# A change to a kernel

A Trainium2 kernel in raw Bass. Each change is traced through the code before it is run; then its result is given, and at the end why.

## The inputs

The reference program's inputs, by name, type and shape:

~~~text
L0_attn_x: float32 [8, 512, 128]
L0_ffn_gate_weight: float32 [64, 128]
L0_ffn_e_bias: float32 [64]
L0_ffn_w1: float32 [64, 64, 128]
L0_ffn_w2: float32 [64, 128, 64]
L0_ffn_w3: float32 [64, 64, 128]
L0_ffn_shared_gate: float32 [128, 128]
L0_ffn_shared_up: float32 [128, 128]
L0_ffn_shared_down: float32 [128, 128]
~~~

## The kernel

This version passes the check below. Parts that the changes do not touch are left out, as marked.

~~~python
from contextlib import ExitStack
import concourse.bass as bass
from concourse import mybir
ALU = mybir.AluOpType
ACT = mybir.ActivationFunctionType
AX = mybir.AxisListType
F32 = mybir.dt.float32
BF16 = mybir.dt.bfloat16
I32 = mybir.dt.int32
U32 = mybir.dt.uint32
P = 128
BATCHES, TOKENS, DIM = 8, 512, 128
HEADS = 16
HD = DIM // HEADS
TILES = TOKENS // P
# ... lines 16 to 20 left out
EXPERTS, TOP, GROUPS, TOP_GROUPS = 64, 8, 8, 4
# ... lines 22 to 24 left out
FF = 64
SCALE = 2.5
NORM_EPS = 1e-5
ALL_TOKENS = BATCHES * TOKENS
REC = DIM + EXPERTS + 1
W_COL, TOK_COL = DIM, DIM + EXPERTS
SUMS = 4
ACC_ROWS = ALL_TOKENS + CAP
# ... lines 33 to 47 stand in the diff
PHASES = {"prologue": PREP_JOBS, "first": PREP_JOBS, "mid": list(SLOT_OF), "last": POST_JOBS, "epilogue": POST_JOBS}
RUNS = {"prologue": 1, "first": 1, "mid": BATCHES - 2, "last": 1, "epilogue": 1}
PREP_STEPS = ["high", "rest", "middle", "low", "square", "norms", "largest",
# ... lines 51 to 62 stand in the diff
    with ExitStack() as ctx:
        def sb(name, shape, dt=F32):
            return ctx.enter_context(nc.sbuf_tensor(name, shape, dt))
        def psum(name, shape, dt=F32):
            return ctx.enter_context(nc.psum_tensor(name, shape, dt))
        def sem(name):
            return ctx.enter_context(nc.semaphore(name))
        records = nc.dram_tensor("records", (SLOTS, REC), F32, kind="Internal").ap()
        sums = [nc.dram_tensor(f"sums{j}", (ACC_ROWS, DIM), F32, kind="Internal").ap() for j in range(SUMS)]
# ... lines 72 to 80 left out
        token = sb("token", [P, TILES])
# ... lines 82 to 88 left out
        w2n = sb("w2n", [P, EXPERTS, FF])
        X = sb("X", [P, BATCHES * TILES * DIM])
        V = sb("V", [P, TILES, HEADS, VCOLS])
        centred = sb("centred", [P, 3, TILES * DIM])
# ... lines 93 to 96 left out
        slow_flag = sb("slow_flag", [P, BATCHES], I32)
        neg_small = sb("neg_small", [P, 1])
        shift = sb("shift", [P, BATCHES])
        AK = sb("AK", [P, TILES, HEADS, HEAD_ROWS], BF16)
        AQ = sb("AQ", [P, TILES, HEADS, HEAD_ROWS], BF16)
        LR = sb("LR", [P, HEADS // 2, 2, TOKENS], BF16)
        E = sb("E", [P, 2, QUAD, 2, TOKENS])
        OT = sb("OT", [P, TOKENS])
        rden = sb("rden", [P, TILES, QUAD])
        O = sb("O", [P, TILES, DIM])
# ... lines 107 to 111 left out
        rstd0 = sb("rstd0", [P, TILES])
# ... lines 113 to 115 left out
        x1 = sb("x1", [P, TILES, DIM])
        x1T = sb("x1T", [P, TOKENS])
        eg = sb("eg", [P, TOKENS])
        sg = sb("sg", [P, TOKENS])
        hT = sb("hT", [P, TOKENS])
        el = sb("el", [P, TILES * EXPERTS])
        scores = sb("scores", [P, TILES * EXPERTS])
        sfc = sb("sfc", [P, TILES * EXPERTS])
        hi4 = sb("hi4", [P, 32, 4])
        lo4 = sb("lo4", [P, 32, 4])
        hi2 = sb("hi2", [P, 32, 2])
        t2 = sb("t2", [P, 32, 2])
        u2 = sb("u2", [P, 32, 2])
        lo2 = sb("lo2", [P, 32, 2])
        hi1 = sb("hi1", [P, 32])
        t1 = sb("t1", [P, 32])
        u1 = sb("u1", [P, 32])
# ... lines 133 to 141 left out
        mask = sb("mask", [P, TILES * EXPERTS])
        mask_b = sb("mask_b", [P, TILES, EXPERTS], BF16)
        wsel = sb("wsel", [P, TILES * EXPERTS])
        wsum = sb("wsum", [P, TILES])
        count = sb("count", [P, EXPERTS])
        pos = sb("pos", [P, TILES * EXPERTS])
# ... lines 148 to 151 left out
        rec = sb("rec", [P, TILES, REC])
# ... lines 153 to 157 left out
        eh = X[:, 4 * GROUP_OF * REC:4 * GROUP_OF * REC + 2 * GROUP_OF * FF].rearrange(
            "p (s i f) -> p s i f", s=2, i=GROUP_OF)
        xeT = free_f32[:, 0:2 * GROUP_OF * CAP].rearrange("p (s c) -> p s c", s=2)
        h = free_f32[:, 8 * CAP:8 * CAP + 8 * FF].rearrange("p (s f) -> p s f", s=2)
        ehT = free_f32[:, 8 * CAP + 8 * FF:12 * CAP + 8 * FF].rearrange("p (s c) -> p s c", s=2)
        ye = centred[:, 0:2, :].rearrange("p s (i d) -> p s i d", i=GROUP_OF)
        weight = sb("weight", [P, 4, GROUP_OF])
        number = sb("number", [P, 4, GROUP_OF])
        target = sb("target", [P, 2, GROUP_OF], U32)
        last_y = [O, x1]
# ... lines 168 to 174 left out
        S = psum("S", [P, 4, 512])
        PV = [psum(f"PV{o}", [P, 512]) for o in range(2)]
        M = [psum(f"M{o}", [P, 512]) for o in range(2)]
        Mb = [m[:, :].bitcast(BF16) for m in M]
# ... lines 179 to 183 left out
        small_ready = sem("small_ready")
# ... lines 185 to 187 left out
        written = [sem(f"written{o}") for o in range(2)]
        read = [sem(f"read{o}") for o in range(2)]
# ... lines 190 to 200 left out
        row_scored = sem("row_scored")
        row_read = sem("row_read")
        row_parts = sem("row_parts")
        post = sem("post")
# ... lines 205 to 210 stand in the diff
        x_turned = sem("x_turned")
        x_copied = sem("x_copied")
# ... lines 213 to 218 stand in the diff
        weighted = sem("weighted")
        taken = sem("taken")
        added = [sem(f"added{j}") for j in range(SUMS)]
        parts_loaded = [sem(f"parts_loaded{j}") for j in range(2)]
# ... lines 223 to 228 left out
        def wait(eng, s, value):
            if isinstance(value, int):
                if value > 0:
                    eng.wait_ge(s, value)
            else:
                eng.wait_ge(s, value)
                eng.sem_inc(carrier, 1)
        def jobs_before(phase, b, bank):
            n = 0
            for name, jobs in PHASES.items():
                here = sum(BANK[j] == bank for j in jobs)
# ... lines 240 to 242 left out
        def job(phase, b, name):
            bank = BANK[name]
            here = [j for j in PHASES[phase] if BANK[j] == bank]
            return bank, jobs_before(phase, b, bank) + here.index(name)
        epilogue_end = [jobs_before("epilogue", 0, o) + sum(BANK[j] == o for j in POST_JOBS) for o in range(2)]
        def prep_at(q, step):
            return q * len(PREP_STEPS) + PREP_STEPS.index(step) + 1
        def post_at(p, step):
            return p * len(POST_STEPS) + POST_STEPS.index(step) + 1
        def act_post_at(p, step):
            return p * len(ACT_POST_STEPS) + ACT_POST_STEPS.index(step) + 1
# ... lines 254 to 257 left out
        def tokens_of(t, q, i=0, n=TILES):
            return t[:, bass.ds(q * TILES * DIM + i * DIM, n * DIM)]
        def iterations(eng, body):
            body("first", 0)
            with eng.Fori(1, BATCHES - 1) as b:
# ... lines 263 to 266 left out
        def _(sp):
# ... lines 268 to 280 left out
            sp.wait_ge(small_ready, 3)
# ... lines 282 to 287 left out
            sp.dma_start(w13[0:FF, :, :], w1.rearrange("e f h -> f e h")).then_inc(weights_loaded, 16)
            sp.dma_start(w13[FF:P, :, :], w3.rearrange("e f h -> f e h")).then_inc(weights_loaded, 16)
            sp.dma_start(w2n[:, :, :], w2.rearrange("e h f -> h e f")).then_inc(weights_loaded, 16)
            sp.wait_ge(scattered, 16 * BATCHES * TILES * TOP)
# ... lines 292 to 305 left out
            for j in range(SUMS):
                sp.wait_ge(added[j], 16 * STEPS)
# ... lines 308 to 320 left out
            with sp.Fori(0, BATCHES // 2 - 1) as r:
# ... lines 322 to 324 left out
            for u in range(2):
                store(BATCHES - 2 + u, u)
            for u in range(2):
                sp.wait_ge(stored[u], 16 * BATCHES // 2)
        @block.gpsimd
        def _(pool):
            def fill(t, value):
                nc.gpsimd.memset(t, value).then_inc(setup, 1)
            fill(mean_w[:, :], 1.0 / TOKENS)
# ... lines 334 to 344 left out
            fill(blank[:, 0:TOK_COL], 0.0)
# ... lines 346 to 356 left out
            nc.gpsimd.memset(AK[:, :, :, ROWS:ROWS + PARTS], 1.0).then_inc(constants, 1)
            def reduce_all(q):
                wait(pool, prep, prep_at(q, "largest"))
# ... lines 360 to 365 stand in the diff
                        pool.indirect_dma_start(
                            records, bass.IndirectOffsetOnAxis(ap=index[:, i * TOP + k:i * TOP + k + 1], axis=0),
                            rec[:, i, :], None, bounds_check=SLOTS - 1, oob_is_err=False).then_inc(scattered, 16)
                wait(pool, scattered, 16 * TILES * TOP * (p + 1))
                pool.sem_inc(record_free, 1)
            def batch(phase, b):
                if phase != "last":
                    reduce_all(b + 1)
                if phase != "first":
# ... lines 375 to 380 stand in the diff
            pool.wait_ge(dram_blank, 16 * SUMS)
            def add_rows(s, u):
                wait(pool, weighted, s + 1)
                for j in range(SUMS):
                    if not isinstance(s, int) or s >= 1:
                        wait(pool, added[j], 16 * s)
                    pool.indirect_dma_start(
                        sums[j], bass.IndirectOffsetOnAxis(ap=target[:, u, j:j + 1], axis=0),
                        ye[:, u, j, :], None, bounds_check=ACC_ROWS - 1, oob_is_err=True,
                        compute_op=ALU.add).then_inc(added[j], 16)
            for s in range(2):
                add_rows(s, s)
            with pool.Fori(1, STEPS // 2) as r:
# ... lines 394 to 396 left out
        def _(pe):
            def begin(phase, b, name):
                bank, n = job(phase, b, name)
                wait(pe, read[bank], n)
                return bank
            def mean(phase, b, q):
                wait(pe, x_loaded, 16 * (q + 1))
                m = begin(phase, b, "mean")
                for i in range(TILES):
                    mm = pe.matmul(M[m][:, 0:DIM], mean_w[:, :], tokens_of(X, q, i, 1), start=i == 0, stop=i == TILES - 1)
                mm.then_inc(written[m], 1)
            def turn(phase, b, q, j):
# ... lines 409 to 411 left out
                for side, A in enumerate((AK, AQ)):
                    for i in range(TILES):
                        mm = pe.transpose(Mb[m][:, side * TOKENS + i * P:side * TOKENS + (i + 1) * P],
                                          A[:, i, 2 * j:2 * j + 2, :].rearrange("p a c -> p (a c)"), ident_b[:, :])
                mm.then_inc(written[m], 1)
            def xt(phase, b, p):
                wait(pe, post, post_at(p, "x1_3"))
                m = begin(phase, b, "xt")
                for i in range(TILES):
                    mm = pe.transpose(M[m][:, i * P:(i + 1) * P], x1[:, i, :], ident[:, :])
                mm.then_inc(written[m], 1)
            def xt_copied(phase, b):
                bank, n = job(phase, b, "xt")
                wait(pe, read[bank], n + 1)
            def gate(phase, b, p):
                xt_copied(phase, b)
                m = begin(phase, b, "gate")
                pe.matmul(M[m][:, :], small_T[:, 1, :], x1T[:, :], start=True, stop=True).then_inc(written[m], 1)
            def logits(phase, b, p):
# ... lines 431 to 434 left out
                mm.then_inc(written[m], 1)
            def up(phase, b, p):
                m = begin(phase, b, "up")
                pe.matmul(M[m][:, :], small_T[:, 2, :], x1T[:, :], start=True, stop=True).then_inc(written[m], 1)
            def down(phase, b, p):
                bank, n = job(phase, b, "up")
                wait(pe, read[bank], n + 1)
# ... lines 442 to 445 left out
                mm.then_inc(written[m], 1)
            def positions(phase, b, p):
                wait(pe, post, post_at(p, "maskb"))
# ... lines 449 to 454 left out
                mm.then_inc(written[m], 1)
            def totals(phase, b, p):
# ... lines 457 to 459 left out
                mm.then_inc(written[m], 1)
# ... lines 461 to 497 left out
            def row_maxima(b):
# ... lines 499 to 519 left out
                with pe.Else():
                    pe.sem_inc(row_scored, 24)
            def batch(phase, b):
                for o in range(2):
                    wait(pe, read[o], jobs_before(phase, b, o))
                wait(pe, prep, prep_at(b, "shift"))
                row_maxima(b)
                for slot in range(SLOTS_PER_BATCH):
# ... lines 528 to 532 left out
                    if slot == 0 and phase != "first":
                        turn_quad(b - 1, QUADS - 1)
                    if slot in (6, 10, 14):
                        turn_quad(b, (slot - 6) // 4)
                    for name, at in SLOT_OF.items():
                        if at == slot and name in PHASES[phase]:
# ... lines 539 to 542 left out
            mean("prologue", 0, 0)
# ... lines 544 to 551 left out
            pe.wait_ge(small_ready, 5)
            iterations(pe, batch)
            turn_quad(BATCHES - 1, QUADS - 1)
            for name in POST_JOBS:
                run_job("epilogue", BATCHES, name)
            pe.wait_ge(weights_loaded, 16 * 3)
            for n in range(WEIGHT_JOBS):
                bank = n % 2
                pe.wait_ge(read[bank], epilogue_end[bank] + n // 2)
                for i in range(4):
# ... lines 562 to 566 left out
                    mm = pe.transpose(M[bank][:, i * P:(i + 1) * P], src, ident[:, :])
                mm.then_inc(written[bank], 1)
            def turn_x(s, u):
                if not isinstance(s, int) or s >= 2:
                    wait(pe, x_copied, s - 1)
                wait(pe, slots_loaded, 16 * (s + 1))
                for i in range(GROUP_OF):
                    mm = pe.transpose(S[:, u % 2, i * CAP:(i + 1) * CAP], slots_in[:, u % 4, i * REC:i * REC + DIM],
                                      ident[:, :])
# ... lines 576 to 582 stand in the diff
                                   w13_flat[:, bass.ds((GROUP_OF * s + i) * P, P)], start=True, stop=True)
                mm.then_inc(up_done, 1)
# ... lines 585 to 591 stand in the diff
            def down_step(s, u):
                wait(pe, h_copied, s + 1)
                for r in range(2):
                    mm = pe.matmul(M[u % 2][:, 2 * r * DIM:(2 * r + 2) * DIM], ehT[:, u % 2, r * CAP:(r + 1) * CAP],
                                   w2bd_flat[:, bass.ds((2 * s + r) * 2 * DIM, 2 * DIM)], start=True, stop=True)
# ... lines 597 to 599 left out
            for o in range(2):
                pe.wait_ge(read[o], epilogue_end[o] + WEIGHT_JOBS // 2)
            pe.wait_ge(pv_read, QUADS * BATCHES)
            pe.wait_ge(exp_done, CHUNKS * BATCHES)
            def step(s, u):
                whole = not isinstance(s, int)
                if whole or s < STEPS:
                    turn_x(s, u)
                if whole or 0 <= s - 1 < STEPS:
                    up_step(s - 1, u - 1)
                if whole or 0 <= s - 2 < STEPS:
                    turn_h(s - 2, u - 2)
                if whole or 0 <= s - 3 < STEPS:
                    if whole or s - 3 >= 2:
                        wait(pe, weighted, s - 4)
                    down_step(s - 3, u - 3)
            for s in range(8):
                step(s, s)
            with pe.Fori(2, STEPS // 4) as r:
                for u in range(4):
                    step(4 * r + u, u + 4)
            for s in range(STEPS, STEPS + 3):
                step(s, s)
        @block.scalar
        def _(act):
            def norm_start(p):
                wait(act, post, post_at(p, "moments3"))
# ... lines 627 to 632 stand in the diff
                nc.scalar.activation(eg[:, :], M[bank][:, :], ACT.Exp, scale=-1.0).then_inc(act_post, 1)
            def exp_logits(phase, b, p):
                bank, n = job(phase, b, "logits")
                wait(act, written[bank], n + 1)
                nc.scalar.activation(el[:, :], M[bank][:, 0:TILES * EXPERTS], ACT.Exp, scale=-1.0
                                     ).then_inc(read[bank], 1)
            def copy_quad(b, g):
# ... lines 640 to 642 left out
                nc.scalar.copy(OT[:, :], PV[g % 2][:, :]).then_inc(quad_copied, 1)
            def batch(phase, b):
                wait(act, prep, prep_at(b, "shift"))
                for slot in range(SLOTS_PER_BATCH):
                    u = slot // 2
                    for i in range(2 * (slot % 2), 2 * (slot % 2) + 2):
# ... lines 649 to 651 left out
                        wait(act, scored, b * CHUNKS + n + 1)
                        nc.scalar.activation(E[:, u % 2, i, :, :], S[:, 2 * (n % 2):2 * (n % 2) + 2, :], ACT.Exp,
                                             bias=shift[:, bass.ds(b, 1)]).then_inc(exp_done, 1)
                        if slot == 0 and i == 0 and phase != "first":
# ... lines 656 to 661 stand in the diff
                        nc.scalar.copy(V[:, :, :, 0:HD],
                                       tokens_of(X, b).rearrange("p (i h d) -> p i h d", i=TILES, h=HEADS)
                                       ).then_inc(v_built, 1)
# ... lines 665 to 682 stand in the diff
                    nc.scalar.copy(w13[:, 4 * n:4 * n + 4, :], M[1][:, :].rearrange("p (a c) -> p a c", a=4)
                                   ).then_inc(read[1], 1)
                else:
                    r = 4 * (n - EXPERTS // 4)
                    act.wait_ge(w2_cleared, 1)
                    src = M[1][:, :].rearrange("p (a c) -> p a c", a=4)
                    nc.scalar.copy(w2bd[0:FF, r:r + 4, 0:DIM], src[0:FF, :, :])
                    nc.scalar.copy(w2bd[FF:P, r:r + 4, DIM:2 * DIM], src[FF:P, :, :]).then_inc(read[1], 1)
            def copy_x(s, u):
                wait(act, x_turned, s + 1)
                if not isinstance(s, int) or s >= 2:
                    wait(act, up_done, s - 1)
                nc.scalar.copy(xeT[:, u % 2, :], S[:, u % 2, :]).then_inc(x_copied, 1)
# ... lines 696 to 710 stand in the diff
                for u in range(2):
                    step(2 * r + u, u + 2)
            step(STEPS, STEPS)
            def last_norm(q, u):
                wait(act, summed, sum_at(q, "moments3"))
                nc.scalar.activation(last_log[:, u, :], last_moments[:, u, :, 1], ACT.Ln, bias=eps[:, :]).then_inc(act_fin, 1)
                wait(act, act_fin, 2 * q + 1)
                nc.scalar.activation(last_rstd0[:, u, :], last_log[:, u, :], ACT.Exp, scale=-0.5).then_inc(act_fin, 1)
            with act.Fori(0, BATCHES // 2) as r:
# ... lines 720 to 722 left out
        def _(dve):
            v = nc.vector
            def refine(step, after, ready, moments, rstd0, rstd):
                step("veps", v.tensor_scalar(veps[:, :], moments[:, :, 1], NORM_EPS, None, ALU.add))
                ready()
                step("r2", v.tensor_tensor(r2[:, :], rstd0, rstd0, ALU.mult))
# ... lines 729 to 731 left out
                step("corr", v.tensor_scalar(r2[:, :], r2[:, :], -0.5, 1.5, ALU.mult, ALU.add))
                after("corr")
                step("rstd", v.tensor_tensor(rstd, r2[:, :], rstd0, ALU.mult))
# ... lines 735 to 741 left out
            def leave(b, g):
                src = PV[g % 2][:, :].rearrange("p (i h c) -> p i h c", i=TILES, h=QUAD)
                wait(dve, quad_turned, QUADS * b + g + 1)
                wait(dve, pv_read, QUADS * b + g)
                v.reciprocal(rden[:, :, :], src[:, :, :, HD]).then_inc(pv_recip, 1)
                wait(dve, pv_recip, QUADS * b + g + 1)
                dst = O[:, :, g * QUAD * HD:(g + 1) * QUAD * HD].rearrange("p i (h d) -> p i h d", h=QUAD)
                v.tensor_tensor(dst, src[:, :, :, 0:HD], rden[:, :, :].unsqueeze(3).to_broadcast([P, TILES, QUAD, HD]),
                                ALU.mult).then_inc(pv_read, 1)
            def row_maxima(b):
                flag = dve.value_load(slow_flag[0:1, bass.ds(b, 1)], min_val=0, max_val=1)
                with dve.If(flag > 0):
                    for hd in range(HEADS):
                        wait(dve, row_scored, b * 24 + hd + 1)
                        v.tensor_reduce(row_max[:, hd, :], S[:, :, :], AX.X, ALU.max, negate=True).then_inc(row_read, 1)
# ... lines 757 to 768 left out
                    for q in range(HEADS // 2):
                        wait(dve, row_scored, b * 24 + HEADS + q + 1)
                        v.tensor_copy(LR[:, q, 1, :], Sb[:, 0:TOKENS]).then_inc(row_read, 1)
                    v.memset(AQ[:, :, :, ROWS:ROWS + PARTS], 0.0).then_inc(row_parts, 1)
                with dve.Else():
                    dve.sem_inc(row_read, 24)
                    dve.sem_inc(row_parts, 6)
            def operand(A, lo, hi):
                return A[:, :, :, lo:hi].rearrange("p i h c -> p (i h) c")
            def prep_parts(phase, b, q, step, after):
                bank, n = job(phase, b, "mean")
                wait(dve, written[bank], n + 1)
                wait(dve, x_loaded, 16 * (q + 1))
                v.tensor_tensor(xc[:, :].rearrange("p (i d) -> p i d", i=TILES),
                                tokens_of(X, q).rearrange("p (i d) -> p i d", i=TILES),
                                M[bank][:, 0:DIM].unsqueeze(1).to_broadcast([P, TILES, DIM]),
                                ALU.subtract).then_inc(read[bank], 1)
                wait(dve, read[bank], n + 1)
# ... lines 787 to 795 left out
            def prep_rows(step, after):
                step("square", v.tensor_tensor(square[:, :], xc[:, :], xc[:, :], ALU.mult))
                after("square")
                step("norms", v.tensor_reduce(norms[:, :], square[:, :].rearrange("p (g d) -> p g d", d=HD), AX.X, ALU.add))
# ... lines 800 to 818 left out
            def take_turned(phase, b, j):
                bank, n = job(phase, b, f"lr{j}")
                wait(dve, written[bank], n + 1)
                v.tensor_copy(LR[:, j, :, :].rearrange("p a t -> p (a t)"), Mb[bank]).then_inc(read[bank], 1)
# ... lines 823 to 825 left out
                def step(self, name, ins):
                    assert self.names[self.order] == name, (self.names[self.order], name)
                    self.order += 1
                    ins.then_inc(self.s, 1)
                def after(self, name):
                    wait(dve, self.s, self.base + self.names.index(name) + 1)
            def post_norm(p, t):
                t.step("y", v.tensor_tensor(O[:, :, :].rearrange("p i d -> p (i d)"), O[:, :, :].rearrange("p i d -> p (i d)"),
                                            tokens_of(X, p), ALU.add))
                t.after("y")
                moments_of(t.step, t.after, O, stats, moments)
            def post_x1(p, t):
                t.after("moments3")
                refine(t.step, t.after, lambda: wait(dve, act_post, act_post_at(p, "rstd0")),
                       moments, rstd0[:, :], rstd[:, :])
# ... lines 841 to 868 stand in the diff
                                              ALU.add))
                t.after("sfc")
                s8 = sfc[:, :].rearrange("p (g e) -> p g e", e=PER_GROUP)
                t.step("hi4", v.tensor_tensor(hi4[:, :, :], s8[:, :, 0:4], s8[:, :, 4:8], ALU.max))
                t.step("lo4", v.tensor_tensor(lo4[:, :, :], s8[:, :, 0:4], s8[:, :, 4:8], ALU.min))
                t.after("lo4")
                t.step("hi2", v.tensor_tensor(hi2[:, :, :], hi4[:, :, 0:2], hi4[:, :, 2:4], ALU.max))
                t.step("t2", v.tensor_tensor(t2[:, :, :], hi4[:, :, 0:2], hi4[:, :, 2:4], ALU.min))
                t.step("u2", v.tensor_tensor(u2[:, :, :], lo4[:, :, 0:2], lo4[:, :, 2:4], ALU.max))
                t.after("u2")
                t.step("lo2", v.tensor_tensor(lo2[:, :, :], t2[:, :, :], u2[:, :, :], ALU.max))
                t.step("hi1", v.tensor_tensor(hi1[:, :], hi2[:, :, 0], hi2[:, :, 1], ALU.max))
                t.step("t1", v.tensor_tensor(t1[:, :], hi2[:, :, 0], hi2[:, :, 1], ALU.min))
                t.after("lo2")
                t.step("u1", v.tensor_tensor(u1[:, :], lo2[:, :, 0], lo2[:, :, 1], ALU.max))
                t.after("u1")
                t.step("lo1", v.tensor_tensor(lo1[:, :], t1[:, :], u1[:, :], ALU.max))
                t.after("lo1")
                t.step("gs", v.tensor_tensor(gs[:, :, :].rearrange("p i g -> p (i g)"), hi1[:, :], lo1[:, :], ALU.add))
# ... lines 888 to 899 left out
                t.step("rank", v.tensor_reduce(rank[:, :], gt[:, :, :, :].rearrange("p i a c -> p (i a) c"), AX.X, ALU.add))
                t.after("rank")
                t.step("keep", v.tensor_scalar(keep[:, :], rank[:, :], float(TOP_GROUPS), None, ALU.is_lt))
# ... lines 903 to 906 left out
                t.step("tmp0", v.tensor_scalar(tmp[:, :], tmp[:, :], 0.0, None, ALU.add))
# ... lines 908 to 914 left out
                t.step("mask", v.tensor_tensor(mask[:, :], left[:, :], tmp[:, :], ALU.not_equal))
                t.after("mask")
                t.step("maskb", v.tensor_copy(mask_b[:, :, :].rearrange("p i e -> p (i e)"), mask[:, :]))
            def post_shared_out(phase, b, p):
                bank, n = job(phase, b, "down")
                wait(dve, written[bank], n + 1)
                v.tensor_tensor(tokens_of(Z, p), M[bank][:, :], x1[:, :, :].rearrange("p i d -> p (i d)"), ALU.add
                                ).then_inc(read[bank], 1)
            def post_record(p, t):
                ie = lambda a: a[:, :].rearrange("p (i e) -> p i e", i=TILES)
                t.step("wsel", v.tensor_tensor(wsel[:, :], mask[:, :], scores[:, :], ALU.mult))
                t.after("wsel")
                t.step("wsum", v.tensor_reduce(wsum[:, :], ie(wsel), AX.X, ALU.add))
                t.after("wsum")
                t.step("wsum2", v.tensor_scalar(wsum[:, :], wsum[:, :], 1e-20, 1.0 / SCALE, ALU.add, ALU.mult))
                t.after("wsum2")
                t.step("wrec", v.reciprocal(wsum[:, :], wsum[:, :]))
                t.after("wrec")
# ... lines 933 to 942 stand in the diff
                wait(dve, written[bank], n + 1)
                v.tensor_tensor(ie(pos), M[bank][:, 0:TILES * EXPERTS].rearrange("p (i e) -> p i e", i=TILES),
                                count[:, :].unsqueeze(1).to_broadcast([P, TILES, EXPERTS]), ALU.add).then_inc(read[bank], 1)
                wait(dve, read[bank], n + 1)
                t.step("kept", v.scalar_tensor_tensor(kept[:, :], pos[:, :], float(CAP), mask[:, :], ALU.is_lt, ALU.mult))
                t.step("room", v.tensor_tensor(ie(key), slot_base[:, :].unsqueeze(1).to_broadcast([P, TILES, EXPERTS]),
                                               ie(pos), ALU.subtract))
                t.after("room")
                t.step("key", v.tensor_tensor(key[:, :], key[:, :], kept[:, :], ALU.mult))
                t.after("key")
                for i in range(TILES):
                    t.step(f"slots{i}", v.max(best[:, i, :], ie(key)[:, i, :]))
                t.after("slots3")
                t.step("index", v.tensor_scalar(index[:, :], best[:, :, :].rearrange("p i k -> p (i k)"), -1.0,
                                                float(SLOTS), ALU.mult, ALU.add))
            def post_totals(phase, b, p):
                bank, n = job(phase, b, "totals")
                wait(dve, written[bank], n + 1)
                v.tensor_tensor(count[:, :], M[bank][:, 0:EXPERTS], count[:, :], ALU.add).then_inc(read[bank], 1)
            def batch(phase, b):
                p, q = b - 1, b + 1
                t = Steps(post, POST_STEPS, p * len(POST_STEPS))
                w = Steps(prep, PREP_STEPS, q * len(PREP_STEPS))
                with_post, with_prep = phase != "first", phase != "last"
                row_maxima(b)
                if with_post:
                    leave(p, QUADS - 1)
                    wait(dve, pv_read, QUADS * b)
                    post_norm(p, t)
                if with_prep:
# ... lines 973 to 1007 stand in the diff
            v.memset(PV[0][:, :], 0.0).then_inc(banks_clear, 1)
            v.memset(PV[1][:, :], 0.0).then_inc(banks_clear, 1)
            dve.wait_ge(setup, SETUP)
            v.tensor_copy(slot_base[:, :], slot_base_i[:, :]).then_inc(small_ready, 1)
            v.tensor_copy(token[:, :], token_i[:, :]).then_inc(small_ready, 1)
            v.tensor_copy(blank[:, TOK_COL:REC], blank_i[:, :]).then_inc(small_ready, 1)
# ... lines 1014 to 1017 left out
            for j in range(8):
                take_turned("prologue", 0, j)
            prep_shift(0, w.step, w.after)
            dve.wait_ge(small_turned, 1)
            v.tensor_copy(small_T[:, 0, 0:EXPERTS], PV[1][:, 0:EXPERTS]).then_inc(small_ready, 1)
            v.tensor_copy(small_T[:, 1:4, :], PV[1][:, P:4 * P].rearrange("p (a c) -> p a c", a=3)).then_inc(small_ready, 1)
            dve.wait_ge(small_loaded, 16 * 5)
            dve.wait_ge(small_ready, 5)
            iterations(dve, batch)
            p = BATCHES - 1
            t = Steps(post, POST_STEPS, p * len(POST_STEPS))
            leave(p, QUADS - 1)
# ... lines 1030 to 1038 stand in the diff
            post_totals("epilogue", BATCHES, p)
            v.memset(w2bd, 0.0).then_inc(w2_cleared, 1)
            dve.wait_ge(w2_cleared, 1)
            for n in range(0, WEIGHT_JOBS, 2):
                dve.wait_ge(written[0], epilogue_end[0] + n // 2 + 1)
                src = M[0][:, :].rearrange("p (a c) -> p a c", a=4)
                if n < EXPERTS // 4:
                    v.tensor_copy(w13[:, 4 * n:4 * n + 4, :], src).then_inc(read[0], 1)
                else:
# ... lines 1048 to 1065 stand in the diff
                wait(dve, h_turned, s + 1)
                if not isinstance(s, int) or s >= 2:
                    wait(dve, down_done, s - 1)
                v.tensor_copy(ehT[:, u % 2, :], PV[u % 2][:, 0:2 * CAP]).then_inc(h_copied, 1)
            def take_weights(s, u):
# ... lines 1071 to 1073 left out
                v.tensor_copy(weight[:, u % 4, :], slots_flat[:, bass.ds((u % 4) * GROUP_OF * REC + W_COL + GROUP_OF * s,
                                                                        GROUP_OF, step=REC + 1)])
                v.tensor_copy(number[:, u % 4, :], slots_in[:, u % 4, TOK_COL::REC]).then_inc(taken, 1)
            def weigh_step(s, u):
# ... lines 1078 to 1083 left out
                for i in range(GROUP_OF):
                    last = v.tensor_scalar(ye[:, u % 2, i, :], M[u % 2][:, i * DIM:(i + 1) * DIM],
                                           weight[:, u % 4, i:i + 1], None, ALU.mult)
                last.then_inc(weighted, 1)
            def step(s, u):
                whole = not isinstance(s, int)
# ... lines 1090 to 1100 stand in the diff
                for u in range(4):
                    step(4 * r + u, u + 4)
            for s in range(STEPS, STEPS + 3):
                step(s, s)
            def last_sum(q, even, u):
# ... lines 1106 to 1110 left out
                t.step("a01", v.tensor_tensor(a[:, :], sums_in[:, SUMS * u, :], sums_in[:, SUMS * u + 1, :], ALU.add))
                t.step("a23", v.tensor_tensor(c[:, :], sums_in[:, SUMS * u + 2, :], sums_in[:, SUMS * u + 3, :], ALU.add))
                t.after("a23")
                t.step("sum", v.tensor_tensor(a[:, :], a[:, :], c[:, :], ALU.add))
# ... lines 1115 to 1117 left out
                t.step("y", v.tensor_tensor(y[:, :, :].rearrange("p i d -> p (i d)"), a[:, :], tokens_of(Z, q), ALU.add))
                t.after("y")
                moments_of(t.step, t.after, y, last_stats[:, u], last_moments[:, u])
            def last_out(q, even, u):
# ... lines 1122 to 1129 left out
                for i in range(TILES):
                    t.step(f"out{i}", v.tensor_scalar(normed[:, u, i * DIM:(i + 1) * DIM], last_y[u][:, i, :],
# ... lines 1132 to 1138 left out
            with dve.Fori(1, BATCHES // 2 - 1) as r:
# ... lines 1140 to 1143 left out
            last_sum(BATCHES - 1, BATCHES - 2, 1)
# ... lines 1145 to 1161 left out
~~~

## The check

Each version is built for the chip and then run in the instruction-level simulator with its race detector on. The run must end, and the outputs must be finite and agree with the reference within bounds. A version can fail by a data race, a semaphore race, a deadlock, NaN or inf, wrong values, a read of memory that it has not written, or a refusal by the build. The simulator fills memory that was never written with NaN and refuses most reads of bytes that still belong to an earlier tile.

## Change 1, to the kernel above

~~~diff
--- before.py
+++ after.py
@@ -33,15 +33,16 @@
 GROUP_OF = 4
 STEPS = EXPERTS // GROUP_OF
 BELOW_ALL = -1e30
+LARGEST_LOG = 1e19
 QUAD = 4
 QUADS = HEADS // QUAD
 UNITS = 2 * QUADS
 SLOTS_PER_BATCH = 2 * UNITS
 CHUNKS = 2 * HEADS
-BANK = {"mean": 0, "xt": 1, "gate": 0, "logits": 1, "up": 0, "down": 1, "pos": 1, "totals": 1,
-        "lr0": 0, "lr1": 0, "lr2": 0, "lr3": 1, "lr4": 0, "lr5": 1, "lr6": 0, "lr7": 1}
-SLOT_OF = {"mean": 0, "xt": 3, "gate": 4, "logits": 5, "up": 6, "down": 8, "lr0": 8, "pos": 9, "lr1": 9,
-           "totals": 10, "lr2": 10, "lr3": 11, "lr4": 12, "lr5": 13, "lr6": 15, "lr7": 15}
+BANK = {"mean": 0, "xt": 1, "gate": 0, "logits": 1, "up": 1, "lr0": 0, "lr1": 1, "down": 0, "lr2": 1, "lr3": 0,
+        "pos": 1, "lr4": 0, "totals": 1, "lr5": 1, "lr6": 0, "lr7": 1}
+SLOT_OF = {"mean": 0, "xt": 4, "gate": 5, "logits": 5, "up": 6, "lr0": 7, "lr1": 7, "down": 8, "lr2": 8, "lr3": 11,
+           "pos": 11, "lr4": 12, "totals": 12, "lr5": 13, "lr6": 15, "lr7": 15}
 PREP_JOBS = ["mean"] + [f"lr{j}" for j in range(8)]
 POST_JOBS = ["xt", "gate", "logits", "up", "down", "pos", "totals"]
 WEIGHT_JOBS = EXPERTS // 4 + EXPERTS // 8
@@ -51,12 +52,12 @@
               "r24", "r40", "l0", "l24", "l40", "slow", "neg_small", "shift"]
 POST_STEPS = (["y"] + [f"stats{i}" for i in range(4)] + [f"moments{i}" for i in range(4)]
               + ["veps", "r2", "vr2", "corr", "rstd"] + [f"x1_{i}" for i in range(4)]
-              + ["g1", "grec", "s1", "scores", "sfc", "hi4", "lo4", "hi2", "t2", "u2", "lo2", "hi1", "t1", "u1",
+              + ["g1", "s1", "scores", "sfc", "hi4", "lo4", "hi2", "t2", "u2", "lo2", "hi1", "t1", "u1",
                  "lo1", "gs", "ge", "gt", "geL", "beats", "rank", "keep", "tmp", "tmp0"]
               + [f"top{i}" for i in range(4)] + [f"rest{i}" for i in range(4)]
-              + ["mask", "maskb", "wsel", "wsum", "wsum2", "wrec", "recw", "recx", "rectok", "tokens",
+              + ["mask", "maskb", "wsel", "wsum", "wsum2", "wrec", "recw",
                  "kept", "room", "key"] + [f"slots{i}" for i in range(4)] + ["index"])
-ACT_POST_STEPS = ["log", "rstd0", "exp_gate"]
+ACT_POST_STEPS = ["log", "rstd0", "exp_gate", "gate_log", "gate_sigmoid"]
 SUM_STEPS = ["a01", "a23", "sum", "y"] + [f"stats{i}" for i in range(4)] + [f"moments{i}" for i in range(4)]
 OUT_STEPS = ["veps", "r2", "vr2", "corr", "rstd"] + [f"out{i}" for i in range(4)]
 def post_norm_block(nc, x, gate_w, e_bias, w1, w2, w3, s_gate, s_up, s_down, out):
@@ -205,6 +206,7 @@
         act_post = sem("act_post")
         scattered = sem("scattered")
         record_free = sem("record_free")
+        record = sem("record")
         w2_cleared = sem("w2_cleared")
         w2_ready = sem("w2_ready")
         slots_loaded = sem("slots_loaded")
@@ -213,6 +215,7 @@
         up_done = sem("up_done")
         exp_up = sem("exp_up")
         silu = sem("silu")
+        sigmoid = sem("sigmoid")
         h_turned = sem("h_turned")
         h_copied = sem("h_copied")
         down_done = sem("down_done")
@@ -360,6 +363,12 @@
                 nc.gpsimd.partition_all_reduce(largest_all[:, :], largest[:, :], P, bass.bass_isa.ReduceOp.max
                                                ).then_inc(all_reduced, 1)
             def scatter(p):
+                wait(pool, post, post_at(p, "x1_3"))
+                nc.gpsimd.tensor_copy(rec[:, :, 0:DIM], x1[:, :, :]).then_inc(record, 1)
+                nc.gpsimd.tensor_copy(rec[:, :, TOK_COL], token[:, :]).then_inc(record, 1)
+                wait(pool, record, 3 * p + 2)
+                nc.gpsimd.tensor_scalar(token[:, :], token[:, :], float(TOKENS), None, ALU.add).then_inc(record, 1)
+                wait(pool, record, 3 * p + 3)
                 wait(pool, post, post_at(p, "index"))
                 for i in range(TILES):
                     for k in range(TOP):
@@ -375,6 +384,7 @@
                     scatter(b - 1)
             reduce_all(0)
             pool.wait_ge(records_blank, 16)
+            pool.wait_ge(small_ready, 3)
             pool.sem_inc(record_free, 1)
             iterations(pool, batch)
             scatter(BATCHES - 1)
@@ -576,7 +586,7 @@
                 mm.then_inc(x_turned, 1)
             def up_step(s, u):
                 if not isinstance(s, int) or s >= 2:
-                    wait(pe, silu, 4 * s - 4)
+                    wait(pe, silu, 3 * s - 3)
                 wait(pe, x_copied, s + 1)
                 for i in range(GROUP_OF):
                     mm = pe.matmul(S[:, 2 + u % 2, i * P:(i + 1) * P], xeT[:, u % 2, i * CAP:(i + 1) * CAP],
@@ -585,7 +595,7 @@
             def turn_h(s, u):
                 if not isinstance(s, int) or s >= 2:
                     wait(pe, h_copied, s - 1)
-                wait(pe, silu, 4 * s + 4)
+                wait(pe, silu, 3 * s + 3)
                 for r in range(2):
                     mm = pe.transpose(PV[u % 2][:, r * P:(r + 1) * P], h[:, u % 2, r * P:(r + 1) * P], ident[:, :])
                 mm.then_inc(h_turned, 1)
@@ -627,6 +637,15 @@
                 nc.scalar.activation(log_v[:, :], moments[:, :, 1], ACT.Ln, bias=eps[:, :]).then_inc(act_post, 1)
                 wait(act, act_post, act_post_at(p, "log"))
                 nc.scalar.activation(rstd0[:, :], log_v[:, :], ACT.Exp, scale=-0.5).then_inc(act_post, 1)
+            def copy_x1T(phase, b):
+                bank, n = job(phase, b, "xt")
+                wait(act, written[bank], n + 1)
+                nc.scalar.copy(x1T[:, :], M[bank][:, :]).then_inc(read[bank], 1)
+            def gate_sigmoid(p):
+                wait(act, post, post_at(p, "g1"))
+                nc.scalar.activation(eg[:, :], sg[:, :], ACT.Ln).then_inc(act_post, 1)
+                wait(act, act_post, act_post_at(p, "gate_log"))
+                nc.scalar.activation(eg[:, :], eg[:, :], ACT.Exp, scale=-1.0).then_inc(act_post, 1)
             def exp_gate(phase, b, p):
                 bank, n = job(phase, b, "gate")
                 wait(act, written[bank], n + 1)
@@ -656,6 +675,12 @@
                             copy_quad(b - 1, QUADS - 1)
                         if slot in (6, 10, 14) and i == 0:
                             copy_quad(b, (slot - 6) // 4)
+                        if phase != "first" and i == 0:
+                            if slot == SLOT_OF["xt"] + 1:
+                                copy_x1T(phase, b)
+                            if slot == SLOT_OF["gate"] + 1:
+                                exp_gate(phase, b, b - 1)
+                                exp_logits(phase, b, b - 1)
                     if slot == 0:
                         wait(act, unit_weighed, b * UNITS)
                         wait(act, x_loaded, 16 * (b + 1))
@@ -665,18 +690,18 @@
                     if phase != "first":
                         if slot == 2:
                             norm_start(b - 1)
-                        if slot == SLOT_OF["gate"]:
-                            exp_gate(phase, b, b - 1)
-                        if slot == SLOT_OF["logits"]:
-                            exp_logits(phase, b, b - 1)
+                        if slot == SLOT_OF["gate"] + 1:
+                            gate_sigmoid(b - 1)
             nc.scalar.preload_act_table_set("natural_log_exp_and_others")
             act.wait_ge(setup, SETUP)
             act.wait_ge(banks_clear, 2)
             iterations(act, batch)
             copy_quad(BATCHES - 1, QUADS - 1)
             norm_start(BATCHES - 1)
+            copy_x1T("epilogue", BATCHES)
             exp_gate("epilogue", BATCHES, BATCHES - 1)
             exp_logits("epilogue", BATCHES, BATCHES - 1)
+            gate_sigmoid(BATCHES - 1)
             for n in range(1, WEIGHT_JOBS, 2):
                 act.wait_ge(written[1], epilogue_end[1] + n // 2 + 1)
                 if n < EXPERTS // 4:
@@ -696,15 +721,23 @@
             def exp_step(s, u):
                 wait(act, up_done, s + 1)
                 if not isinstance(s, int) or s >= 2:
-                    wait(act, silu, 4 * s - 4)
-                nc.scalar.activation(eh[:, u % 2, :, :], S[:, 2 + u % 2, :].rearrange(
-                    "p (i c) -> p i c", i=GROUP_OF)[:, :, 0:FF], ACT.Exp, scale=-1.0).then_inc(exp_up, 1)
+                    wait(act, silu, 3 * s - 3)
+                e = eh[:, u % 2, :, :]
+                nc.scalar.activation(e, S[:, 2 + u % 2, :].rearrange("p (i c) -> p i c", i=GROUP_OF)[:, :, 0:FF],
+                                     ACT.Exp, scale=-1.0).then_inc(exp_up, 1)
+            def sigmoid_step(s, u):
+                e = eh[:, u % 2, :, :]
+                wait(act, silu, 3 * s + 1)
+                nc.scalar.activation(e, e, ACT.Ln).then_inc(sigmoid, 1)
+                wait(act, sigmoid, 2 * s + 1)
+                nc.scalar.activation(e, e, ACT.Exp, scale=-1.0).then_inc(sigmoid, 1)
             def step(s, u):
                 whole = not isinstance(s, int)
                 if whole or s < STEPS:
                     copy_x(s, u)
                 if whole or 0 <= s - 1 < STEPS:
                     exp_step(s - 1, u - 1)
+                    sigmoid_step(s - 1, u - 1)
             step(0, 0)
             step(1, 1)
             with act.Fori(1, STEPS // 2) as r:
@@ -841,28 +874,24 @@
                 for i in range(TILES):
                     t.step(f"x1_{i}", v.tensor_scalar(x1[:, i, :], O[:, i, :], moments[:, i, 0:1], rstd[:, i:i + 1],
                                                       ALU.subtract, ALU.mult))
-            def post_x1T(phase, b):
-                bank, n = job(phase, b, "xt")
-                wait(dve, written[bank], n + 1)
-                v.tensor_copy(x1T[:, :], M[bank][:, :]).then_inc(read[bank], 1)
             def post_shared(phase, b, p, t):
                 wait(dve, act_post, act_post_at(p, "exp_gate"))
-                t.step("g1", v.tensor_scalar(sg[:, :], eg[:, :], 1.0, None, ALU.add))
-                t.after("g1")
-                t.step("grec", v.reciprocal(eg[:, :], sg[:, :]))
-                t.after("grec")
+                t.step("g1", v.tensor_scalar(sg[:, :], eg[:, :], LARGEST_LOG, 1.0, ALU.min, ALU.add))
+            def post_shared_h(phase, b, p, t):
+                wait(dve, act_post, act_post_at(p, "gate_sigmoid"))
                 bank, n = job(phase, b, "gate")
                 v.tensor_tensor(sg[:, :], M[bank][:, :], eg[:, :], ALU.mult).then_inc(read[bank], 1)
                 wait(dve, read[bank], n + 1)
                 bank, n = job(phase, b, "up")
                 wait(dve, written[bank], n + 1)
                 v.tensor_tensor(hT[:, :], M[bank][:, :], sg[:, :], ALU.mult).then_inc(read[bank], 1)
-            def post_route(phase, b, p, t):
+            def post_scores(phase, b, p, t):
                 bank, n = job(phase, b, "logits")
                 wait(dve, read[bank], n + 1)
                 t.step("s1", v.tensor_scalar(scores[:, :], el[:, :], 1.0, None, ALU.add))
                 t.after("s1")
                 t.step("scores", v.reciprocal(scores[:, :], scores[:, :]))
+            def post_route(p, t):
                 t.after("scores")
                 ie = lambda a: a[:, :].rearrange("p (i e) -> p i e", i=TILES)
                 t.step("sfc", v.tensor_tensor(ie(sfc), ie(scores), bias[:, :].unsqueeze(1).to_broadcast([P, TILES, EXPERTS]),
@@ -933,10 +962,6 @@
                 wait(dve, record_free, p + 1)
                 t.step("recw", v.tensor_tensor(rec[:, :, W_COL:W_COL + EXPERTS], ie(scores),
                                                wsum[:, :].unsqueeze(2).to_broadcast([P, TILES, EXPERTS]), ALU.mult))
-                t.step("recx", v.tensor_copy(rec[:, :, 0:DIM], x1[:, :, :]))
-                t.step("rectok", v.tensor_copy(rec[:, :, TOK_COL], token[:, :]))
-                t.after("rectok")
-                t.step("tokens", v.tensor_scalar(token[:, :], token[:, :], float(TOKENS), None, ALU.add))
             def post_pos(phase, b, p, t):
                 bank, n = job(phase, b, "pos")
                 ie = lambda a: a[:, :].rearrange("p (i e) -> p i e", i=TILES)
@@ -973,35 +998,37 @@
                     prep_parts(phase, b, q, w.step, w.after)
                 if with_post:
                     post_x1(p, t)
-                    post_x1T(phase, b)
                 if with_prep:
                     prep_rows(w.step, w.after)
                 if with_post:
                     post_shared(phase, b, p, t)
-                    post_route(phase, b, p, t)
-                    post_shared_out(phase, b, p)
+                    post_scores(phase, b, p, t)
+                    post_shared_h(phase, b, p, t)
+                if with_prep:
+                    take_turned(phase, b, 0)
+                    take_turned(phase, b, 1)
                 leave(b, 0)
                 if with_post:
+                    post_route(p, t)
+                    post_shared_out(phase, b, p)
+                if with_prep:
+                    take_turned(phase, b, 2)
+                    take_turned(phase, b, 3)
+                if with_post:
                     post_record(p, t)
+                    post_pos(phase, b, p, t)
+                leave(b, 1)
                 if with_prep:
-                    take_turned(phase, b, 0)
-                if with_post:
-                    post_pos(phase, b, p, t)
-                if with_prep:
-                    take_turned(phase, b, 1)
+                    take_turned(phase, b, 4)
                 if with_post:
                     post_totals(phase, b, p)
                 if with_prep:
-                    take_turned(phase, b, 2)
-                leave(b, 1)
-                if with_prep:
-                    for j in range(3, 6):
-                        take_turned(phase, b, j)
+                    take_turned(phase, b, 5)
                     prep_shift(q, w.step, w.after)
                 leave(b, 2)
                 if with_prep:
-                    for j in range(6, 8):
-                        take_turned(phase, b, j)
+                    take_turned(phase, b, 6)
+                    take_turned(phase, b, 7)
                     assert w.order == len(PREP_STEPS)
                 if with_post:
                     assert t.order == len(POST_STEPS)
@@ -1030,9 +1057,10 @@
             wait(dve, pv_read, QUADS * BATCHES)
             post_norm(p, t)
             post_x1(p, t)
-            post_x1T("epilogue", BATCHES)
             post_shared("epilogue", BATCHES, p, t)
-            post_route("epilogue", BATCHES, p, t)
+            post_scores("epilogue", BATCHES, p, t)
+            post_shared_h("epilogue", BATCHES, p, t)
+            post_route(p, t)
             post_shared_out("epilogue", BATCHES, p)
             post_record(p, t)
             post_pos("epilogue", BATCHES, p, t)
@@ -1048,18 +1076,18 @@
                     r = 4 * (n - EXPERTS // 4)
                     v.tensor_copy(w2bd[0:FF, r:r + 4, 0:DIM], src[0:FF, :, :])
                     v.tensor_copy(w2bd[FF:P, r:r + 4, DIM:2 * DIM], src[FF:P, :, :]).then_inc(read[0], 1)
+            def add_one(s, u):
+                e = eh[:, u % 2, :, :]
+                wait(dve, exp_up, s + 1)
+                v.tensor_scalar(e, e, LARGEST_LOG, 1.0, ALU.min, ALU.add).then_inc(silu, 1)
             def silu_step(s, u):
                 up_ = S[:, 2 + u % 2, :].rearrange("p (i c) -> p i c", i=GROUP_OF)
                 e = eh[:, u % 2, :, :]
-                wait(dve, exp_up, s + 1)
+                wait(dve, sigmoid, 2 * s + 2)
                 if not isinstance(s, int) or s >= 2:
                     wait(dve, h_turned, s - 1)
-                v.tensor_scalar(e, e, 1.0, None, ALU.add).then_inc(silu, 1)
-                wait(dve, silu, 4 * s + 1)
-                v.reciprocal(e, e).then_inc(silu, 1)
-                wait(dve, silu, 4 * s + 2)
                 v.tensor_tensor(e, up_[:, :, 0:FF], e, ALU.mult).then_inc(silu, 1)
-                wait(dve, silu, 4 * s + 3)
+                wait(dve, silu, 3 * s + 2)
                 v.tensor_tensor(h[:, u % 2, :].rearrange("p (i f) -> p i f", i=GROUP_OF), up_[:, :, FF:2 * FF], e,
                                 ALU.mult).then_inc(silu, 1)
             def copy_h(s, u):
@@ -1090,11 +1118,13 @@
                 if whole or s < STEPS:
                     take_weights(s, u)
                 if whole or 0 <= s - 1 < STEPS:
-                    silu_step(s - 1, u - 1)
+                    add_one(s - 1, u - 1)
                 if whole or 0 <= s - 2 < STEPS:
                     copy_h(s - 2, u - 2)
                 if whole or 0 <= s - 3 < STEPS:
                     weigh_step(s - 3, u - 3)
+                if whole or 0 <= s - 1 < STEPS:
+                    silu_step(s - 1, u - 1)
             for s in range(8):
                 step(s, s)
             with dve.Fori(2, STEPS // 4) as r:
~~~

### Trace

1. The hunks, in diff order.
- Constants: `LARGEST_LOG`; `BANK` and `SLOT_OF` remap the jobs of M[0] and M[1], with xt at slot 4 and gate and logits at 5.
- Step lists: `grec`, `recx`, `rectok`, `tokens` leave `POST_STEPS`; `gate_log`, `gate_sigmoid` join `ACT_POST_STEPS`.
- New semaphores `record`, `sigmoid`.
- Pool `scatter`: fills `rec` from x1 and token, advances token; the pool waits `small_ready` 3.
- PE: `silu` thresholds go from 4 to 3 per step.
- ACT: `copy_x1T` (M to x1T), `gate_sigmoid` (sg, eg), new call sites in the slot loop and in the epilogue; `sigmoid_step` in the expert loop.
- DVE: `post_x1T` removed, `post_shared` split, `post_scores` split off, batch order changed, record copies removed; `add_one` and `silu_step`.

2. Job numbering. In mid, `list(SLOT_OF)` gives bank 0: mean, gate, lr0, down, lr3, lr4, lr6 (7). Bank 1: xt, logits, up, lr1, lr2, pos, totals, lr5, lr7 (9). PE issues by slot and then by dict order, which is the same order. PREP_JOBS gives bank 0 mean, lr0, lr3, lr4, lr6 (5) and bank 1 lr1, lr2, lr5, lr7 (4), also in slot order. POST_JOBS: bank 0 gate, down; bank 1 xt, logits, up, pos, totals. The numbering holds in every phase.

3. Do the reads follow that order? DVE in mid: mean in `prep_parts`, gate and up in `post_shared_h`, lr0, lr1, down, lr2, lr3, pos, lr4, totals, lr5, lr6, lr7. Bank 0 matches. Bank 1 matches provided ACT supplies xt and then logits before up. Those two increments now both depend on ACT.

4. Does turning LR earlier overwrite live operands? Two chunks per slot make one head per slot. lr0 and lr1 at slot 7 replace heads 0 to 3, lr2 at slot 8 replaces heads 4 and 5, and lr3 at 11 replaces 6 and 7. Those heads are scored by then, and DVE waits on `written[bank]` of a transpose that PE issues later. No hazard appears.

5. When does ACT run `copy_x1T` in a batch? The loop is `for i in range(2 * (slot % 2), 2 * (slot % 2) + 2)`. Even slots give i = 0, 1; odd slots give i = 2, 3. The new lines are
`if phase != "first" and i == 0:` with `if slot == SLOT_OF["xt"] + 1:` inside.
`SLOT_OF["xt"]` is 4, so the call needs slot 5. At slot 5, i is 2 and then 3, so the guard is false both times. At slots 4 and 6, where i reaches 0, the slot test is false. The call is therefore never emitted in mid or last. The older guards use slots 0, 6, 10, 14, all even. The gate test needs slot 6, which is even, so `exp_gate` and `exp_logits` are emitted.

6. Could lines 649 to 651 rebind i? They are left out. The printed `E[:, u % 2, i, :, :]` has four entries per unit with `u = slot // 2`, which needs i to run 0 to 3 over two slots. That agrees with the printed range.

7. Does anything else supply the xt increment? `post_x1T` is deleted from DVE, definition and calls. The other `copy_x1T` call is in the epilogue, after `iterations(act, batch)`.

8. First affected batch, b = 1. Bank 1 has had 4 jobs in the prologue and 4 in "first", so xt has n = 8 and `begin` waits for read[1] >= 8, which is met. PE transposes xt at slot 4 and increments written[1] to 9. At slot 5 gate runs `xt_copied`: `wait(pe, read[bank], n + 1)`, that is read[1] >= 9. The next increments of read[1] in program order are:
- ACT `exp_logits` at slot 6, waiting written[1] >= 10, which PE gives only after gate;
- DVE `up` in `post_shared_h`, behind `wait(dve, act_post, ... "exp_gate")`;
- lr1, later on DVE.
None can come first. ACT itself stops, at slot 6 on `exp_gate`'s wait for written[0] of gate or earlier on a score. DVE stops at `post_shared`. Pool's `scatter(0)` stops on `index`. read[1] stays at 8 and all four stop.

9. Does an earlier failure exist in the prologue or "first"? There DVE runs the prep jobs and `leave` but none of the post jobs. lr0 and lr1 are taken before `leave(b, 0)`: PE issues `turn_quad(b, 0)` at slot 6 and lr0 at 7, and neither waits on `leave(0)` in the printed lines. The DVE's own queue then reaches `leave`. No cycle shows.

10. `eg` and `sg`: ACT's Ln waits for g1, Exp waits for gate_log, and DVE multiplies after gate_sigmoid. The clamp at 1e19 keeps Ln's input finite. These are ordered.

11. Pool record: the copies read x1 after `x1_3` and `rec` is free after the previous `scattered` wait. `post_x1` of the next batch rewrites x1, and no printed DVE wait names `record`. The all-reduce that DVE waits for in between is queued on the pool before this scatter. That is a possible write-after-read race, but it needs batch 2, and batch 1 does not finish.

12. Expert loop: `add_one` makes silu 3s+1, ACT waits for it and raises sigmoid to 2s+2, and `silu_step` brings silu to 3s+3. PE waits 3s+3 in `turn_h` and 3s-3 for reuse. The counts agree.

13. Weighing: the missing `copy_x1T` is certain on every schedule and is met in batch 1, before the possible x1 race. The forecast is that PE waits for ever on read[1] >= 9 at gate, with ACT, DVE and Pool stopped behind it.

Verdict before the run: it deadlocks (chance of passing: 3 in 100).

### Result

The version deadlocked.

~~~text
DeadlockException: Deadlock detected!
simulate(): machine quiescent with 5 timeline(s) still parked — deadlock:
  Core 0: DVE waits for ACT, ACT waits for PE, PE waits for DVE.
  The program has branches, so an instruction said to be still to come may never run.
  Core 0: DVE is stuck at I-4259 (EventSemaphore, just before kernel.py:879): act_post (Sem128) is 2 and must be >= 3. ACT I-3263 (Activation, kernel.py:637) adds 1 on each pass of its loop, and ACT is stuck in that loop at I-3312; 14 more instructions would add to it.
  Core 0: ACT is stuck at I-3312 (EventSemaphore, just before kernel.py:672): scored (Sem115) is 44 and must be >= 45. PE I-1489 (Matmult, kernel.py:486) adds 1 on each pass of its loop, and PE is stuck in that loop at I-1645; 63 more instructions would add to it.
  Core 0: PE is stuck at I-1645 (EventSemaphore, just before kernel.py:439): read1 (Sem112) is 8 and must be >= 9. DVE I-4286 (TensorTensor, kernel.py:887) would add 1, but comes 15 instructions after I-4259, where DVE is stuck; 28 more instructions would add to it.
  Core 0: PL is stuck at I-339 (EventSemaphore, just before kernel.py:375): post (Sem127) is 18 and must be >= 64. DVE I-4125 (TensorTensor, kernel.py:866) adds 1 on each pass of its loop, and DVE is stuck in that loop at I-4259; 191 more instructions would add to it.
  Core 0: SP is stuck at I-83 (DMACopy, kernel.py:301): scattered (Sem129) is 0 and must be >= 4096. PL I-342 (DMACopy, kernel.py:375) would add 16, but comes 2 instructions after I-339, where PL is stuck; 95 more instructions would add to it.
~~~

## Trying a fix

Steps 5 and 8 found it: PE waits at `gate` for read1 at 9, and it stays 8 because odd slot 5 never has i = 0, so `copy_x1T` is not emitted. Step 11's unordered x1 reuse is a separate slip; nothing outside Pool waits on `record`.

~~~diff
--- before.py
+++ after.py
@@ -676,5 +676,5 @@
                         if slot in (6, 10, 14) and i == 0:
                             copy_quad(b, (slot - 6) // 4)
-                        if phase != "first" and i == 0:
+                        if phase != "first" and i == 2 * (slot % 2):
                             if slot == SLOT_OF["xt"] + 1:
                                 copy_x1T(phase, b)
@@ -961,4 +961,5 @@
                 t.after("wrec")
                 wait(dve, record_free, p + 1)
+                wait(dve, record, 3 * p + 2)
                 t.step("recw", v.tensor_tensor(rec[:, :, W_COL:W_COL + EXPERTS], ie(scores),
                                                wsum[:, :].unsqueeze(2).to_broadcast([P, TILES, EXPERTS]), ALU.mult))
~~~

ACT now copies xt after slot 5's first chunk, whose score PE issues before `gate`; slot 6 is unchanged. DVE's wait for 3p + 2 orders the next x1 writes after Pool's copy. Pool needs only `x1_3` and work queued earlier, so no cycle should form. The expert loop has not yet run and may hide another fault, but its printed counts agree. Chance of passing: 82 in 100.

The patched version passed the check.

The run passed, which bears out the guard: at slot 5, `2 * (slot % 2)` is 2, so `copy_x1T` is emitted. That PE scores slot 5 before `gate` rests on left-out lines; the first message agrees, since `scored` had reached 44, all twelve chunks of slots 0 to 5 of batch 1, while PE stood at `gate`. The `record` wait orders Pool's x1 read before the next batch's x1 writes, but no run tested it alone, and a chip was not tried. It can hold DVE before `recw`, which is earlier than the next write of x1 needs; a wait ahead of the `x1_` writes in `post_x1` would hold DVE later.

## Why change 1 failed

A wait needs an increment that some engine can still reach; this rule rests on the code. Before the change, `post_x1T` on DVE copied xt with no guard on i, and the older `i == 0` guards named even slots only.

For x1, a reader on another engine must be ordered before the next write. DVE's own later waits on `post`, such as `t.after("rectok")`, gave that order for its `recx` copy earlier; once Pool makes the copy, a wait that covers Pool's read has to.

On a chip. The same semaphore waits would stay unmet, so it would hang too; not run.

The trace in hindsight. The cause was reached by step 5, and steps 7 and 8 decide that no other increment can come first; these three hold.

Step 8 left ACT's stopping place open; the message puts it at the first chunk of slot 6, before `exp_gate`. Step 6 inferred i from printed indexing because lines there were left out; the passing run agrees with it. Step 4's one head per slot also rests on left-out lines: `i` indexes the `QUAD` axis of `E`, so a unit may score half of each of four heads. In either order the heads it names are scored by then.

Step 11's race on x1 follows from the printed waits: DVE's `record_free` wait comes after that batch's x1 writes and covers only the scatter before. The failing run stopped before it could show. The patched version orders the two, so its pass does not show whether the check would have reported the race.

To carry over. When an instruction whose increment another engine waits for comes under a slot-and-index guard, evaluate the whole guard at the slot that it names and confirm that the call is emitted in every phase whose consumer waits for its increment. When a read moves to another engine, look also for the wait that holds the next write.
